# A change to a kernel

A Trainium2 kernel in raw Bass. Each change is traced through the code before it is run; then its result is given, and at the end why.

## The inputs

From the reference program:

~~~python
kernel_name = 'mk_gnn_ffn_d4_gnn_r16_ae2ca6'
~~~

The reference program's inputs, by name, type and shape:

~~~text
x: float32 [3125, 256]
src: int32 [100000]
dst: int32 [100000]
edge_attr_2: float32 [100000, 2]
edge_attr_3: float32 [100000, 3]
edge_weight: float32 [100000]
L0_gnn_W: float32 [256, 256]
L0_gnn_b: float32 [256]
L0_gnn_W1: float32 [256, 256]
L0_gnn_b1: float32 [256]
L0_gnn_W2: float32 [256, 256]
L0_gnn_b2: float32 [256]
L0_ffn_router_w: float32 [8, 256]
L0_ffn_w1: float32 [8, 256, 256]
L0_ffn_b1: float32 [8, 256]
L0_ffn_w2: float32 [8, 256, 256]
L0_ffn_b2: float32 [8, 256]
L1_gnn_W_forward: float32 [64, 256]
L1_gnn_W_reverse: float32 [64, 256]
L1_gnn_attn_forward: float32 [1, 4, 64]
L1_ffn_Wr: float32 [256, 8]
L1_ffn_br: float32 [8]
L1_ffn_ln_g: float32 [8, 256]
L1_ffn_ln_b: float32 [8, 256]
L1_ffn_W1: float32 [8, 256, 1024]
L1_ffn_b1: float32 [8, 1024]
L1_ffn_W2: float32 [8, 1024, 256]
L1_ffn_b2: float32 [8, 256]
L2_gnn_W: float32 [256, 256]
L2_gnn_a_src: float32 [8, 32]
L2_gnn_a_dst: float32 [8, 32]
L2_gnn_edge_W: float32 [256, 3]
L2_gnn_edge_b: float32 [256]
L2_gnn_bias: float32 [256]
L2_ffn_Wg: float32 [8, 256]
L2_ffn_bg: float32 [8]
L2_ffn_W1: float32 [8, 1024, 256]
L2_ffn_b1: float32 [8, 1024]
L2_ffn_W2: float32 [8, 256, 1024]
L2_ffn_b2: float32 [8, 256]
L3_gnn_W: float32 [3, 256, 256]
L3_gnn_b: float32 [3, 256]
L3_ffn_gate_w: float32 [256, 8]
L3_ffn_gate_b: float32 [8]
L3_ffn_w1: float32 [8, 256, 1024]
L3_ffn_b1: float32 [8, 1024]
L3_ffn_w2: float32 [8, 1024, 256]
L3_ffn_b2: float32 [8, 256]
~~~

## The kernel

This version passes the check below. Parts that the changes do not touch are left out, as marked.

~~~python
import math
from contextlib import ExitStack
import numpy as np
import concourse.bass as bass
from concourse import mybir
F32 = mybir.dt.float32
BF16 = mybir.dt.bfloat16
I32 = mybir.dt.int32
ALU = mybir.AluOpType
ACT = mybir.ActivationFunctionType
AX = mybir.AxisListType
P = 128
N = 3125
D = 256
KD = D // P
NB = -(-N // P)
# ... lines 17 to 26 stand in the diff
HEADS1, F1 = 4, 64
HEADS2, F2 = 8, 32
UN = 5
CT = 5
CH = CT * P
CHUNKS = NB // CT
HALF = CH // 2
BANK = (0, 1, 2, 3, 1)
CAPACITY = max(1, math.ceil(1.25 * N / EXPERTS))
BIG = 1.0e30
# ... lines 37 to 41 left out
RB = {"L1": 304, "L2": 312, "L3": 320}
PARAMS = 328
class Phase:
    def __init__(self, nc, label):
        self.nc, self.label, self.stack, self.sems = nc, label, ExitStack(), []
    def sem(self, name):
        s = self.stack.enter_context(self.nc.semaphore(f"{self.label}_{name}"))
        self.sems.append(s)
        return s
# ... lines 51 to 56 left out
                def _(pool):
                    for s in self.sems:
                        pool.sem_clear(s)
        self.stack.close()
        return False
class Steps:
    def __init__(self, eng, sem):
        self.eng, self.sem, self.base, self.n = eng, sem, 0, 0
    def at(self, base):
        self.base, self.n = base, 0
    def then(self, ins):
        ins.then_inc(self.sem, 1)
        self.n += 1
        self.eng.wait_ge(self.sem, self.base + self.n)
def cols(t, start, count):
    return t[:, bass.ds(start, count)]
def view3(ap, b):
# ... lines 74 to 79 stand in the diff
            (S.ends_d, 1, S.sorted_d, RW, S.raw_d), (S.ends_s, 0, S.sorted_s, 4, S.raw_s))):
        tag = "sd"[which]
        endi = A[:, 0:2 * EC].bitcast(I32)
        bini = A[:, 2 * EC:3 * EC].bitcast(I32)
        binf = A[:, 3 * EC:4 * EC]
        ones = A[:, 4 * EC:5 * EC]
        mask = A[:, 5 * EC:6 * EC]
        cum = A[:, 6 * EC:7 * EC]
        prod = A[:, 7 * EC:8 * EC]
        slot = H[:, 0:EC]
        sloti = H[:, EC:2 * EC].bitcast(I32)
# ... lines 91 to 102 left out
        rec = S.CW[:, 0:EC * width]
        rec3 = view3(rec, width)
        pad = S.T[:, 0:NT * width // 2]
        with Phase(nc, f"rank{tag}") as ph:
            s_load, s_pad, s_fill = ph.sem("edges_loaded"), ph.sem("pad_record_made"), ph.sem("pads_stored")
            s_dve, s_tot, s_cum = ph.sem("vector_step"), ph.sem("totals_ready"), ph.sem("prefix_ready")
            s_iota = ph.sem("tile_numbers")
            with nc.Block() as block:
# ... lines 111 to 121 left out
                def _(pool):
                    pool.iota(tiln.bitcast(I32), [[1, NT]], base=0, channel_multiplier=0).then_inc(s_iota, 1)
                @block.vector
                def _(dve):
# ... lines 126 to 189 left out
                    st.at(third + NB - 1)
                    st.then(dve.tensor_copy(ends, tilf[0:1, :]))
                @block.tensor
                def _(pe):
# ... lines 194 to 231 stand in the diff
        with nc.Block() as block:
            @block.sync
            def _(sp):
                sp.dma_start(S.rec_d, S.sorted_d[0:P * NT, :].rearrange("(p t) w -> p (t w)", p=P)).then_inc(s_load, 16)
                sp.dma_start(S.rec_s, S.sorted_s[0:P * NT, :].rearrange("(p t) w -> p (t w)", p=P)).then_inc(s_load, 16)
                sp.wait_ge(s_load, 32)
def degrees(nc, S):
    rec = view3(S.rec_s, 4)
# ... lines 240 to 242 left out
    with Phase(nc, "degree") as ph:
        s_tile, s_hot, s_mm, s_dve = (ph.sem(n) for n in ("tiles_spread", "one_hots_made", "tiles_multiplied", "vector_step"))
        s_row, s_deg, s_root = ph.sem("tile_row_ready"), ph.sem("degrees_ready"), ph.sem("roots_ready")
        with nc.Block() as block:
# ... lines 247 to 278 left out
            def _(act):
                act.wait_ge(s_deg, 1)
                act.activation(S.dinv, S.dinv, ACT.Sqrt).then_inc(s_root, 1)
                act.activation(S.out_norm, S.out_norm, ACT.Sqrt).then_inc(s_root, 1)
            @block.tensor
            def _(pe):
                pe.sem_inc(s_mm, 4)
# ... lines 286 to 289 left out
                def tile(b, t, start, stop):
                    pe.wait_ge(s_hot, t + 1)
                    pe.matmul(S.ps[:, 2, 0:2 * NB], row[:, b, :], hit[:, b, :],
                              start=start, stop=stop).then_inc(s_mm, 1)
                for b in range(4):
                    tile(b, b, b == 0, False)
                with pe.Fori(1, NT // 4 - 1) as i:
                    for b in range(4):
# ... lines 298 to 314 stand in the diff
    with nc.Block() as block:
        @block.vector
        def _(dve):
            dve.memset(S.A, 0.0)
def aggregate(nc, S, label, rec, width, ends, weighted):
    clear_accumulator(nc, S)
    G = S.T[:, 0:U * D].rearrange("p (b n) -> p b n", b=U)
    IB = S.T[:, U * D:U * D + U].bitcast(I32)
    hot = S.T[:, U * D + U:U * D + U + 4 * P].rearrange("p (b n) -> p b n", b=4)
# ... lines 324 to 339 stand in the diff
                def add(i, b):
                    t = i * U + b
                    dve.wait_ge(s_mm, t + U + 1)
                    n = dve.value_load(ends[0:1, bass.ds(t, 1)], min_val=0, max_val=NB - 1)
                    a = S.A[:, bass.ds(n * AW, D)]
# ... lines 345 to 358 stand in the diff
                with pe.Fori(0, LOOPS) as i:
                    for b in range(U):
                        pe.wait_ge(s_rows[b], gathered + i * 16 + 16)
                        pe.wait_ge(s_hot, i * U + b + 1)
# ... lines 363 to 395 stand in the diff
    allmax = S.T[:, 5 * NT + 4:5 * NT + 8]
    neg = S.T[:, 5 * NT + 8:5 * NT + 12]
    with Phase(nc, "l1softmax") as ph:
        s_dve, s_top, s_all, s_neg, s_exp = (ph.sem(n) for n in ("vector_step", "partition_maxima", "maxima", "negated", "exponentials"))
        with nc.Block() as block:
            @block.vector
            def _(dve):
# ... lines 403 to 408 left out
                dve.tensor_reduce(top, C3[:, :, 0:4].rearrange("p t n -> p n t"), AX.X, ALU.max).then_inc(s_top, 1)
# ... lines 410 to 414 left out
            def _(pool):
                pool.wait_ge(s_top, 1)
                pool.partition_all_reduce(allmax, top, P, S.RMAX).then_inc(s_all, 1)
            @block.scalar
            def _(act):
                act.wait_ge(s_neg, 1)
                for h in range(HEADS1):
                    act.activation(C3[:, :, h:h + 1], C3[:, :, h:h + 1], ACT.Exp, bias=neg[:, h:h + 1]).then_inc(s_exp, 1)
# ... lines 423 to 467 stand in the diff
                                      spread(m[:, b % 4, :].unsqueeze(1), [P, HEADS1, F1]),
                                      spread(p, [P, HEADS1, F1]), ALU.mult).then_inc(s_ready, 1)
                def add(i, b):
                    t = i * U + b
                    dve.wait_ge(s_mm, t + U + 1)
                    n = dve.value_load(S.ends_d[0:1, bass.ds(t, 1)], min_val=0, max_val=NB - 1)
                    a = S.A[:, bass.ds(n * AW, AW)]
# ... lines 475 to 488 stand in the diff
                with pe.Fori(0, LOOPS) as i:
# ... lines 490 to 531 stand in the diff
            "logits_T", "logits_T_copied", "logits_spread", "tile_maxima", "logits_stored"))
# ... lines 533 to 544 stand in the diff
                dve.memset(negb, -BIG).then_inc(s_c, 1)
                dve.tensor_copy(idb, S.ident).then_inc(s_c, 1)
# ... lines 547 to 558 stand in the diff
                                      AX.X, ALU.add).then_inc(s_dots, 1)
                    dve.wait_ge(s_dots, t + 1)
                    dve.wait_ge(s_rows[b], gathered + i * 16 + 16)
                    dve.tensor_tensor(dots[:, j, :], dots[:, j, :], G[:, b, :], ALU.add).then_inc(s_sum, 1)
                    dve.wait_ge(s_sum, t + 1)
                    dve.wait_ge(s_store, t + 1)
                    dve.tensor_tensor(al[:, j, :], dots[:, j, :], ps[:, 2 + j, D:AW], ALU.add).then_inc(s_al, 1)
                def maxima(i, b):
                    t, j = i * U + b, b % 2
                    dve.wait_ge(s_spread, t + 1)
                    dve.tensor_reduce(tm[:, j, :], ps[:, 4 + 2 * j:6 + 2 * j, :].rearrange("p k (h n) -> p (k h) n", h=4),
# ... lines 570 to 580 stand in the diff
                pe.wait_ge(s_w, 16)
# ... lines 582 to 624 stand in the diff
                    act.wait_ge(s_enc, t + 1)
                    act.activation(enc[:, j, :], ps[:, j, 2 * P:2 * P + D], ACT.Relu).then_inc(s_relu, 1)
# ... lines 627 to 636 stand in the diff
            @block.vector
            def _(dve):
                st = Steps(dve, s_dve)
                tmp = S.T[:, 0:NT * 4]
                for part in (C[:, 0:NT * 4], C[:, NT * 4:NT * 8], M):
                    v = tmp[:, 0:part.shape[-1]]
                    st.then(dve.tensor_scalar(v, part, 0.2, None, ALU.mult))
                    st.then(dve.tensor_tensor(part, part, v, ALU.max))
def attend_nodes(nc, S):
# ... lines 646 to 667 stand in the diff
                    dve.wait_ge(s_m, t + 1)
                    dve.tensor_tensor(z[:, j, :], cols(C, t * 8, 8), ps[:, 2 + j, 0:8],
                                      ALU.subtract).then_inc(s_z, 1)
                def weigh(i, b):
                    t, j = i * U + b, b % 2
                    dve.wait_ge(s_ex, t + 1)
                    dve.wait_ge(s_rows[b], gathered + i * 16 + 16)
# ... lines 675 to 678 left out
                def add(i, b):
                    t = i * U + b
                    dve.wait_ge(s_mm, t + U + 1)
                    n = dve.value_load(S.ends_d[0:1, bass.ds(t, 1)], min_val=0, max_val=NB - 1)
                    a = S.A[:, bass.ds(n * AW, AW)]
# ... lines 684 to 698 stand in the diff
                    n = pe.value_load(S.ends_d[0:1, bass.ds(t, 1)], min_val=0, max_val=NB - 1)
                    pe.matmul(ps[:, 2 + j, 0:8], hotT[:, j, :], cols(M, n * 8, 8),
                              start=True, stop=True).then_inc(s_m, 1)
# ... lines 702 to 712 stand in the diff
                    t, j = i * U + b, b % 2
                    act.wait_ge(s_tr, t + 1)
                    act.copy(hotT[:, j, :], ps[:, j, 0:P]).then_inc(s_hotT, 1)
                def exps(i, b):
# ... lines 717 to 724 stand in the diff
    tmp, tmp2 = S.T[:, 200:200 + NB], S.T[:, 240:240 + NB]
    with Phase(nc, label) as ph:
        s_stat, s_dve, s_var, s_root = (ph.sem(n) for n in ("tile_stats", "vector_step", "variances", "roots"))
        with nc.Block() as block:
            @block.vector
            def _(dve):
                with dve.Fori(0, NB) as t:
                    dve.bn_stats(cols(stats, t * 6, 6), cols(S.X, t * D, D)).then_inc(s_stat, 1)
# ... lines 733 to 742 left out
                dve.tensor_scalar(tmp2, tmp, EPS, None, ALU.add).then_inc(s_var, 1)
# ... lines 744 to 752 left out
            def _(act):
                for n in range(1 + again):
                    act.wait_ge(s_var, n + 1)
                    act.activation(S.inv2, tmp2, ACT.Sqrt).then_inc(s_root, 1)
def project(nc, S, label, scratch, prepare, prepare_steps, width, weights, finish, finish_steps,
            stores=(), keep=None, loads=(), out_width=AW):
    take = buffers(scratch)
    rows, rowsT, out = take(UN, D), take(UN, D), take(UN, out_width)
    ps = S.ps
# ... lines 762 to 765 left out
        s_rows, s_tr, s_rowsT, s_prod, s_out, s_fin, s_prep = (ph.sem(n) for n in (
            "rows_ready", "transposed", "transposed_copied", "multiplied", "finished", "finish_step", "prepare_step"))
# ... lines 768 to 851 left out
def moe_prepare(nc, S, layer, residual=False):
# ... lines 853 to 855 left out
    bias = S.PRM[:, RB[layer]:RB[layer] + EXPERTS] if layer in RB else None
# ... lines 857 to 876 left out
    take = buffers(S.H)
# ... lines 878 to 884 left out
        s_dve, s_exp, s_in, s_chosen, s_count = (ph.sem(x) for x in ("vector_step", "exponentials", "shifted", "chosen", "counts"))
# ... lines 886 to 945 left out
            def _(act):
                act.wait_ge(s_in, 1) if layer in ("L0", "L1", "L2", "L3") else None
                if layer == "L2":
                    act.activation(v2, v2, ACT.Exp).then_inc(s_exp, 1)
                else:
                    act.activation(prob, work, ACT.Exp).then_inc(s_exp, 1)
            @block.tensor
            def _(pe):
                if layer == "L3":
                    pe.wait_ge(s_chosen, 1)
                    pe.matmul(S.ps[:, 0, 0:n], S.before, first, start=True, stop=True)
                    pe.matmul(S.ps[:, 1, 0:n], S.ones, first, start=True, stop=True).then_inc(s_count, 1)
def experts(nc, S, layer, hidden, func, w1, w2, b2, target):
    MT = hidden // P
# ... lines 960 to 967 left out
    ps = S.ps
    per_expert = CHUNKS * CT
    with Phase(nc, f"{layer}experts") as ph:
        s_w = [ph.sem(f"weights_{q}") for q in range(2)]
        s_x, s_h, s_hT, s_y, s_yb, s_add = (ph.sem(x) for x in ("scaled_tokens", "hidden", "hidden_T", "outputs", "biased", "added"))
        with nc.Block() as block:
# ... lines 974 to 1028 left out
            def _(dve):
                dve.sem_inc(s_yb, 2)
                dve.sem_inc(s_add, 1)
                with dve.Fori(0, EXPERTS // 2) as pair:
                    for q in range(2):
                        def scale(c):
                            for k in range(KD):
                                col = (pair * 2 + q) * KD + k
                                last = dve.tensor_scalar(xe[:, k, :], x3[:, k, bass.ds(c * CH, CH)],
# ... lines 1038 to 1056 left out
def build(nc, a, out):
# ... lines 1058 to 1060 left out
    S.sorted_d = dram("edges_by_destination", (P * NT + EC, RW))
    S.sorted_s = dram("edges_by_source", (P * NT + EC, 4))
    S.rows256 = dram("node_rows_256", (NP, D))
    S.rows128 = dram("node_rows_128", (NP, P))
    S.rows8 = dram("node_rows_8", (NP, 8))
    S.in_ends, S.raw_d, S.raw_s, S.in_edge_w = a["ends"], a["records_d"], a["records_s"], a["edge_w"]
    with ExitStack() as ctx:
        def sb(name, width, dtype=F32, parts=P):
            return ctx.enter_context(nc.sbuf_tensor(name, [parts, width], dtype))[:, :]
        S.X, S.H, S.T = sb("X", NB * D), sb("H", NB * AW), sb("T", KD * NP)
# ... lines 1071 to 1076 stand in the diff
        (S.mean, S.rstd, S.rstd2, S.inv2, S.dinv, S.out_deg, S.out_norm, S.in_norm, S.both) = (
# ... lines 1078 to 1085 stand in the diff
    ownf = S.A[:, P + 1:P + 2]
    with Phase(nc, "start") as ph:
        s_load, s_iota, s_dve = ph.sem("loaded"), ph.sem("numbers"), ph.sem("vector_step")
        with nc.Block() as block:
            @block.sync
            def _(sp):
                sp.dma_start(S.X, a["x"]).then_inc(s_load, 16)
                sp.dma_start(S.PRM, a["params"]).then_inc(s_load, 16)
                sp.wait_ge(s_load, 32)
            @block.gpsimd
            def _(pool):
                pool.iota(numbers, [[1, P]], base=0, channel_multiplier=0).then_inc(s_iota, 1)
                pool.iota(own, [[0, 1]], base=0, channel_multiplier=1).then_inc(s_iota, 1)
# ... lines 1099 to 1139 left out
        s_load, s_mm, s_dve = ph.sem("loaded"), ph.sem("folded"), ph.sem("copied")
        with nc.Block() as block:
            @block.sync
            def _(sp):
                for dst, src in loads:
                    sp.dma_start(dst, src).then_inc(s_load, 16)
                sp.wait_ge(s_load, 16 * len(loads))
# ... lines 1147 to 1157 left out
            def _(dve):
                dve.wait_ge(s_mm, 1)
                first = min(at for _, _, at in pairs)
                dve.tensor_copy(W[:, :, first:width], S.ps[:, 0:KD, first:width]).then_inc(s_dve, 1)
                dve.wait_ge(s_dve, 1)
def second_graph(nc, S, a):
    layer_stats(nc, S, "L1gstats")
    width = P + 2 * HEADS1
# ... lines 1166 to 1179 left out
        s_dve, s_count, s_root = ph.sem("vector_step"), ph.sem("counts"), ph.sem("roots")
        with nc.Block() as block:
            @block.scalar
            def _(act):
                act.wait_ge(s_count, 1)
                act.activation(S.in_norm, S.in_norm, ACT.Sqrt).then_inc(s_root, 1)
            @block.vector
            def _(dve):
                st = Steps(dve, s_dve)
                count = view3(S.A, AW)[:, :, D + HEADS1:D + HEADS1 + 1].rearrange("p t a -> p (t a)")
                dve.tensor_scalar(S.in_norm, count, 1.0, None, ALU.max).then_inc(s_count, 1)
                dve.wait_ge(s_root, 1)
                st.then(dve.reciprocal(S.in_norm, S.in_norm))
def normalise_heads(nc, S, label, heads, guard, bias=None):
# ... lines 1194 to 1197 left out
        s_dve, s_load = ph.sem("vector_step"), ph.sem("bias_loaded")
        with nc.Block() as block:
            @block.sync
            def _(sp):
                if bias is not None:
                    sp.dma_start(brow, bias).then_inc(s_load, 16)
                    sp.wait_ge(s_load, 16)
# ... lines 1205 to 1222 left out
    width = D + 2 * HEADS2
    W = S.A[:, 4000:4000 + KD * width].rearrange("p (k n) -> p k n", k=KD)
    Wn = S.A[:, 4600:4600 + KD * D].rearrange("p (k n) -> p k n", k=KD)
    att = S.A[:, 5200:5200 + KD * 2 * HEADS2].rearrange("p (k n) -> p k n", k=KD)
# ... lines 1227 to 1240 left out
        s_dve, s_rows, s_store = ph.sem("vector_step"), ph.sem("rows"), ph.sem("stored")
        with nc.Block() as block:
            @block.vector
            def _(dve):
                Steps(dve, s_dve).then(dve.tensor_tensor(S.both, S.rstd, S.out_norm, ALU.mult))
                with dve.Fori(0, NB) as t:
                    dve.tensor_scalar(cols(S.H, t * D, D), cols(S.X, t * D, D), cols(S.mean, t, 1), cols(S.both, t, 1),
                                      ALU.subtract, ALU.mult).then_inc(s_rows, 1)
            @block.sync
            def _(sp):
                sp.wait_ge(s_rows, NB)
                sp.dma_start(S.rows256.rearrange("(t p) n -> p t n", p=P), view3(S.H[:, 0:NB * D], D)).then_inc(s_store, 16)
                sp.wait_ge(s_store, 16)
# ... lines 1254 to 1262 left out
        last = hop == 2
# ... lines 1264 to 1270 left out
        s_dve, s_out = ph.sem("vector_step"), ph.sem("stored")
        s_done = ph.sem("nodes_ready")
# ... lines 1273 to 1314 left out
def layout(v):
# ... lines 1316 to 1337 left out
    a["L1_W"] = np.concatenate([f32("L1_gnn_W_forward"), f32("L1_gnn_W_reverse")])
    a["L1_WT"], a["L1_attn"] = a["L1_W"].T, f32("L1_gnn_attn_forward")[0].T
    a["L2_W"], a["L2_WT"] = f32("L2_gnn_W"), f32("L2_gnn_W").T
    att = np.zeros((HEADS2, F2, 2, HEADS2), np.float32)
# ... lines 1342 to 1348 stand in the diff
        if n == 2:
            w1, w2 = w1.transpose(0, 2, 1), w2.transpose(0, 2, 1)
        a[f"L{n}_w1"], a[f"L{n}_w2"] = w1.reshape(EXPERTS * D, -1), w2.reshape(-1, D)
# ... lines 1352 to 1362 left out
~~~

## The check

Each version is built for the chip and then run in the instruction-level simulator with its race detector on. The run must end, and the outputs must be finite and agree with the reference within bounds. A version can fail by a data race, a semaphore race, a deadlock, NaN or inf, wrong values, a read of memory that it has not written, or a refusal by the build. The simulator fills memory that was never written with NaN and refuses most reads of bytes that still belong to an earlier tile.

## Change 1, to the kernel above

~~~diff
--- before.py
+++ after.py
@@ -17,10 +17,11 @@
 NP = NB * P
 E = 100000
 EC = -(-E // P)
-U = 8
+U = 16
 NT = -(-((E + NB * (P - 1)) // P) // U) * U
 LOOPS = NT // U
-GROUP = U // 2
+GROUP = 4
+UP = 8
 RW = 8
 AW = D + 8
 EXPERTS = 8
@@ -74,6 +75,9 @@
     return ap.rearrange("p (a b) -> p a b", b=b)
 def spread(ap, shape):
     return ap.to_broadcast(shape)
+def settle(pool, sem, count, S, scrap):
+    pool.wait_ge(sem, count)
+    pool.tensor_tensor(scrap, S.ones[:, 0:1], S.ones[:, 0:1], ALU.mult)
 def sort_edges(nc, S):
     A, H = S.A, S.H
     for which, (ends, key, table, width, load) in enumerate((
@@ -194,38 +198,41 @@
                     pe.wait_ge(s_tot, NB)
                     pe.matmul(S.ps[:, 0, 0:NB], S.before, tot, start=True, stop=True)
                     pe.matmul(S.ps[:, 1, 0:NB], S.ones, tot, start=True, stop=True).then_inc(s_cum, 1)
-        full = EC // U * U
+        full = EC // UP * UP
         with Phase(nc, f"place{tag}") as ph:
             s_out, so_far = S.records_stored, list(S.stored_so_far)
-            stage = S.T[:, 0:U * width]
-            slots = S.T[:, U * RW:U * RW + U].bitcast(I32)
+            s_staged, s_dve = ph.sem("records_staged"), ph.sem("scrap_ready")
+            stage = S.T[:, 0:UP * width]
+            slots = S.T[:, UP * RW:UP * RW + UP].bitcast(I32)
+            scrap = S.T[:, 100:101]
             with nc.Block() as block:
                 @block.gpsimd
                 def _(pool):
-                    def group(k, g, n, sent):
+                    def group(k, g, n, sent, staged):
                         if sent is not None:
                             for b in range(g * GROUP, g * GROUP + n):
                                 pool.wait_ge(s_out[b], so_far[b] + sent)
                         pool.tensor_copy(stage[:, g * GROUP * width:(g * GROUP + n) * width],
-                                         cols(rec, k * width, n * width))
-                        pool.tensor_copy(slots[:, g * GROUP:g * GROUP + n], cols(sloti, k, n))
-                        pool.drain()
+                                         cols(rec, k * width, n * width)).then_inc(s_staged, 1)
+                        pool.tensor_copy(slots[:, g * GROUP:g * GROUP + n], cols(sloti, k, n)).then_inc(s_staged, 1)
+                        settle(pool, s_staged, staged, S, scrap)
                         for b in range(g * GROUP, g * GROUP + n):
                             pool.indirect_dma_start(
                                 table, bass.IndirectOffsetOnAxis(ap=slots[:, b:b + 1], axis=0),
                                 stage[:, b * width:(b + 1) * width], None).then_inc(s_out[b], 16)
-                    for g in range(2):
-                        group(g * GROUP, g, GROUP, None)
-                    with pool.Fori(1, EC // U) as i:
-                        for g in range(2):
-                            group(i * U + g * GROUP, g, GROUP, i * 16)
+                    groups = UP // GROUP
+                    for g in range(groups):
+                        group(g * GROUP, g, GROUP, None, 2 * (g + 1))
+                    with pool.Fori(1, EC // UP) as i:
+                        for g in range(groups):
+                            group(i * UP + g * GROUP, g, GROUP, i * 16, (i * groups + g + 1) * 2)
                     rest = EC - full
-                    for g in range(2):
+                    for g in range(groups):
                         n = min(GROUP, rest - g * GROUP)
                         if n > 0:
-                            group(full + g * GROUP, g, n, EC // U * 16)
-                    for b in range(U):
-                        S.stored_so_far[b] += (EC // U + (b < rest)) * 16
+                            group(full + g * GROUP, g, n, EC // UP * 16, (EC // UP * groups + g + 1) * 2)
+                    for b in range(UP):
+                        S.stored_so_far[b] += (EC // UP + (b < rest)) * 16
                         pool.wait_ge(s_out[b], S.stored_so_far[b])
     with Phase(nc, "records") as ph:
         s_load = ph.sem("sorted_loaded")
@@ -298,17 +305,43 @@
                         tile(b, i * 4 + b, False, False)
                 for b in range(4):
                     tile(b, NT - 4 + b, False, b == 3)
-def gather(pool, rec, width, table, G, IB, s_rows, s_used):
+def gather(pool, S, rec, width, table, G, IB, s_rows, s_used, s_index):
     rec3 = view3(rec, width)
+    groups = U // GROUP
     with pool.Fori(0, LOOPS) as i:
-        for g in range(2):
+        for g in range(groups):
             pool.wait_ge(s_used, i * U + (g + 1) * GROUP)
             pool.tensor_copy(IB[:, g * GROUP:(g + 1) * GROUP].unsqueeze(2),
-                             rec3[:, bass.ds(i * U + g * GROUP, GROUP), 0:1])
-            pool.drain()
+                             rec3[:, bass.ds(i * U + g * GROUP, GROUP), 0:1]).then_inc(s_index, 1)
+            settle(pool, s_index, i * groups + g + 1, S, S.scrap)
             for b in range(g * GROUP, (g + 1) * GROUP):
                 pool.indirect_dma_start(G[:, b, :], None, table,
                                         bass.IndirectOffsetOnAxis(ap=IB[:, b:b + 1], axis=0)).then_inc(s_rows[b], 16)
+def pipeline(eng, *stages):
+    stages = sorted(stages, key=lambda s: -s[0])
+    for b in range(U):
+        for lag, stage in stages:
+            if b >= lag:
+                stage(0, b - lag)
+    with eng.Fori(1, LOOPS) as i:
+        for b in range(U):
+            for lag, stage in stages:
+                stage(i if b >= lag else i - 1, (b - lag) % U)
+    for b in range(stages[0][0]):
+        for lag, stage in stages:
+            if b < lag:
+                stage(LOOPS - 1, U + b - lag)
+def buffers(region):
+    at = [0]
+    def take(count, width, dtype=F32):
+        words = count * width * (2 if dtype == BF16 else 4) // 4
+        v = region[:, at[0]:at[0] + words]
+        at[0] += words
+        assert at[0] <= region.shape[-1]
+        if dtype != F32:
+            v = v.bitcast(dtype)
+        return v.rearrange("p (b n) -> p b n", b=count)
+    return take
 def word(rec, width, t, w, n=1):
     return view3(rec, width)[:, bass.ds(t, 1), w:w + n].rearrange("p a b -> p (a b)")
 def clear_accumulator(nc, S):
@@ -324,16 +357,16 @@
     with Phase(nc, label) as ph:
         s_rows, gathered = S.rows_gathered, S.gathered
         S.gathered += LOOPS * 16
+        s_index = ph.sem("indices_copied")
         s_hot, s_mm, s_acc = ph.sem("one_hot"), ph.sem("tiles_multiplied"), ph.sem("tiles_added")
         with nc.Block() as block:
             @block.gpsimd
             def _(pool):
-                gather(pool, rec, width, S.rows256, G, IB, s_rows, s_mm)
+                gather(pool, S, rec, width, S.rows256, G, IB, s_rows, s_mm, s_index)
             @block.vector
             def _(dve):
                 def one_hot(i, b):
                     t = i * U + b
-                    dve.wait_ge(s_mm, t + U - 3)
                     dve.tensor_scalar(hot[:, b % 4, :], S.iota, word(rec, width, t, 1),
                                       word(rec, width, t, 2) if weighted else None,
                                       ALU.is_equal, *([ALU.mult] if weighted else [])).then_inc(s_hot, 1)
@@ -345,14 +378,7 @@
                     dve.wait_ge(s_acc, t + 1)
                     dve.tensor_tensor(a, a, S.ps[:, b % 4, 0:D], ALU.add).then_inc(s_acc, 1)
                 dve.sem_inc(s_acc, 1)
-                with dve.Fori(0, LOOPS) as i:
-                    one_hot(i, 0)
-                    one_hot(i, 1)
-                    for b in range(2, U):
-                        one_hot(i, b)
-                        add(i, b - 2)
-                    add(i, U - 2)
-                    add(i, U - 1)
+                pipeline(dve, (0, one_hot), (3, add))
             @block.tensor
             def _(pe):
                 pe.sem_inc(s_mm, U)
@@ -363,33 +389,35 @@
                         pe.matmul(S.ps[:, b % 4, 0:D], hot[:, b % 4, :], G[:, b, :],
                                   start=True, stop=True).then_inc(s_mm, 1)
 def score_edges(nc, S):
-    G = S.T[:, 0:U * 8].rearrange("p (b n) -> p b n", b=U)
-    IB = S.T[:, 2 * U * 8:2 * U * 8 + U].bitcast(I32)
-    tmp = S.T[:, 256:256 + 2 * 32].rearrange("p (k b n) -> p k b n", k=2, b=U)
+    take = buffers(S.T)
+    G, IB = take(U, 8), take(1, U)[:, 0, :].bitcast(I32)
+    half = U // 2
+    tmp = [take(half, 4) for _ in range(4)]
     C3 = view3(S.C, 8)
     rec = view3(S.rec_d, RW)
     with Phase(nc, "l1score") as ph:
         s_rows, gathered = S.rows_gathered, S.gathered
         S.gathered += LOOPS * 16
+        s_index = ph.sem("indices_copied")
         s_done, s_dve = ph.sem("tiles_scored"), ph.sem("vector_step")
         with nc.Block() as block:
             @block.gpsimd
             def _(pool):
                 pool.sem_inc(s_done, U)
-                gather(pool, S.rec_d, RW, S.rows8, G, IB, s_rows, s_done)
-            @block.vector
-            def _(dve):
-                st = Steps(dve, s_dve)
+                gather(pool, S, S.rec_d, RW, S.rows8, G, IB, s_rows, s_done, s_index)
+            @block.vector
+            def _(dve):
                 with dve.Fori(0, LOOPS) as i:
-                    st.at(i)
-                    for b in range(U):
-                        dve.wait_ge(s_rows[b], gathered + i * 16 + 16)
-                    dve.wait_ge(s_done, i * U + U)
-                    d0 = rec[:, bass.ds(i * U, U), 2:3]
-                    d1 = rec[:, bass.ds(i * U, U), 3:4]
-                    dve.tensor_tensor(tmp[:, 0], G[:, 0:U, 0:4], spread(d0, [P, U, 4]), ALU.mult)
-                    st.then(dve.tensor_tensor(tmp[:, 1], G[:, 0:U, 4:8], spread(d1, [P, U, 4]), ALU.mult))
-                    dve.tensor_tensor(C3[:, bass.ds(i * U, U), 0:4], tmp[:, 0], tmp[:, 1], ALU.add).then_inc(s_done, U)
+                    for h in range(2):
+                        for b in range(h * half, (h + 1) * half):
+                            dve.wait_ge(s_rows[b], gathered + i * 16 + 16)
+                        at, fwd, rev = i * U + h * half, tmp[2 * h], tmp[2 * h + 1]
+                        d0, d1 = rec[:, bass.ds(at, half), 2:3], rec[:, bass.ds(at, half), 3:4]
+                        dve.tensor_tensor(fwd, G[:, h * half:(h + 1) * half, 0:4], spread(d0, [P, half, 4]), ALU.mult)
+                        dve.tensor_tensor(rev, G[:, h * half:(h + 1) * half, 4:8], spread(d1, [P, half, 4]),
+                                          ALU.mult).then_inc(s_dve, 1)
+                        dve.wait_ge(s_dve, i * 2 + h + 1)
+                        dve.tensor_tensor(C3[:, bass.ds(at, half), 0:4], fwd, rev, ALU.add).then_inc(s_done, half)
     pen = S.T[:, 0:NT]
     lk = S.T[:, NT:NT + NT * 4].rearrange("p (t n) -> p t n", n=4)
     top = S.T[:, 5 * NT:5 * NT + 4]
@@ -423,45 +451,40 @@
                 act.wait_ge(s_exp, HEADS1)
 def attend_edges(nc, S):
     clear_accumulator(nc, S)
-    G = S.T[:, 0:U * P].rearrange("p (b n) -> p b n", b=U)
-    o = U * P
-    IB = S.T[:, o:o + U].bitcast(I32)
-    o += U
-    hot = S.T[:, o:o + 4 * P].rearrange("p (b n) -> p b n", b=4)
-    o += 4 * P
-    m0 = S.T[:, o:o + 4 * F1].rearrange("p (b n) -> p b n", b=4)
-    o += 4 * F1
-    m = S.T[:, o:o + 4 * F1].rearrange("p (b n) -> p b n", b=4)
-    o += 4 * F1
-    R = S.T[:, o:o + 4 * D].rearrange("p (b n) -> p b n", b=4)
+    take = buffers(S.T)
+    G, IB = take(U, P), take(1, U)[:, 0, :].bitcast(I32)
+    hot, m0, m, R = take(8, P), take(8, F1), take(4, F1), take(4, D)
     rec, C3 = S.rec_d, view3(S.C, 8)
     with Phase(nc, "l1attend") as ph:
         s_rows, gathered = S.rows_gathered, S.gathered
         S.gathered += LOOPS * 16
+        s_index = ph.sem("indices_copied")
         s_fwd, s_msg, s_ready, s_mm, s_acc = (ph.sem(n) for n in (
             "forward_scaled", "message", "rows_weighted", "tiles_multiplied", "tiles_added"))
         with nc.Block() as block:
             @block.gpsimd
             def _(pool):
-                gather(pool, rec, RW, S.rows128, G, IB, s_rows, s_mm)
+                gather(pool, S, rec, RW, S.rows128, G, IB, s_rows, s_mm, s_index)
             @block.scalar
             def _(act):
                 with act.Fori(0, LOOPS) as i:
                     for b in range(U):
                         t = i * U + b
                         act.wait_ge(s_rows[b], gathered + i * 16 + 16)
-                        act.wait_ge(s_mm, t + U - 3)
-                        act.activation(m0[:, b % 4, :], G[:, b, 0:F1], ACT.Copy,
+                        act.wait_ge(s_mm, t + U - 7)
+                        act.activation(m0[:, b % 8, :], G[:, b, 0:F1], ACT.Copy,
                                        scale=word(rec, RW, t, 2)).then_inc(s_fwd, 1)
             @block.vector
             def _(dve):
+                def one_hot(i, b):
+                    dve.tensor_scalar(hot[:, b % 8, :], S.iota, word(rec, RW, i * U + b, 1), None, ALU.is_equal)
+                def message(i, b):
+                    t = i * U + b
+                    dve.wait_ge(s_fwd, t + 1)
+                    dve.scalar_tensor_tensor(m[:, b % 4, :], G[:, b, F1:2 * F1], word(rec, RW, t, 3), m0[:, b % 8, :],
+                                             ALU.mult, ALU.add).then_inc(s_msg, 1)
                 def weigh(i, b):
                     t = i * U + b
-                    dve.wait_ge(s_mm, t + U - 3)
-                    dve.tensor_scalar(hot[:, b % 4, :], S.iota, word(rec, RW, t, 1), None, ALU.is_equal)
-                    dve.wait_ge(s_fwd, t + 1)
-                    dve.scalar_tensor_tensor(m[:, b % 4, :], G[:, b, F1:2 * F1], word(rec, RW, t, 3), m0[:, b % 4, :],
-                                             ALU.mult, ALU.add).then_inc(s_msg, 1)
                     dve.wait_ge(s_msg, t + 1)
                     p = C3[:, bass.ds(t, 1), 0:4].rearrange("p a h -> p (a h)").unsqueeze(2)
                     dve.tensor_tensor(R[:, b % 4, :].rearrange("p (h f) -> p h f", h=HEADS1),
@@ -475,14 +498,7 @@
                     dve.wait_ge(s_acc, t + 1)
                     dve.tensor_tensor(a, a, S.ps[:, b % 4, 0:AW], ALU.add).then_inc(s_acc, 1)
                 dve.sem_inc(s_acc, 1)
-                with dve.Fori(0, LOOPS) as i:
-                    weigh(i, 0)
-                    weigh(i, 1)
-                    for b in range(2, U):
-                        weigh(i, b)
-                        add(i, b - 2)
-                    add(i, U - 2)
-                    add(i, U - 1)
+                pipeline(dve, (0, one_hot), (1, message), (2, weigh), (5, add))
             @block.tensor
             def _(pe):
                 pe.sem_inc(s_mm, U)
@@ -490,42 +506,26 @@
                     for b in range(U):
                         t = i * U + b
                         pe.wait_ge(s_ready, t + 1)
-                        pe.matmul(S.ps[:, b % 4, 0:D], hot[:, b % 4, :], R[:, b % 4, :], start=True, stop=True)
-                        pe.matmul(S.ps[:, b % 4, D:AW], hot[:, b % 4, :],
+                        pe.matmul(S.ps[:, b % 4, 0:D], hot[:, b % 8, :], R[:, b % 4, :], start=True, stop=True)
+                        pe.matmul(S.ps[:, b % 4, D:AW], hot[:, b % 8, :],
                                   cols(S.C, t * 8, 8), start=True, stop=True).then_inc(s_mm, 1)
-def skewed(i, *stages):
-    for x in range(U + len(stages) - 1):
-        for lag, stage in reversed(list(enumerate(stages))):
-            if 0 <= x - lag < U:
-                stage(i, x - lag)
-def buffers(region):
-    at = [0]
-    def take(count, width, dtype=F32):
-        words = count * width * (2 if dtype == BF16 else 4) // 4
-        v = region[:, at[0]:at[0] + words]
-        at[0] += words
-        assert at[0] <= region.shape[-1]
-        if dtype != F32:
-            v = v.bitcast(dtype)
-        return v.rearrange("p (b n) -> p b n", b=count)
-    return take
 def edge_logits(nc, S):
     take = buffers(S.T)
     G, IB = take(U, 8), take(1, U)[:, 0, :].bitcast(I32)
-    hot, hotT, enc, prod = take(2, P), take(2, P), take(2, D), take(2, D)
-    att, attT, dots, al, tm = take(2, 4), take(2, P), take(2, 8), take(2, 8), take(2, 8)
-    alT, pen = take(2, P, BF16), take(4, P, BF16)
+    hot, hotT, enc, prod = take(4, P), take(2, P), take(2, D), take(2, D)
+    att, attT, dots, al, tm = take(2, 4 * GROUP), take(2, P), take(2, 8), take(2, 8), take(2, 8)
+    alT, pen = take(2, P, BF16), take(8, P, BF16)
     sel = take(8, P, BF16)[0:8]
     idb = take(1, P, BF16)[:, 0, :]
-    EW = take(1, D)[0:4, 0, :]
+    EW = take(GROUP, D)[0:4 * GROUP]
     negb = take(1, 2)[:, 0, 0:1]
     rec, C, M, ps = S.rec_d, S.C, S.M, S.ps
     with Phase(nc, "l2logits") as ph:
         s_rows, gathered = S.rows_gathered, S.gathered
         S.gathered += LOOPS * 16
+        s_index = ph.sem("indices_copied")
         s_c, s_w, s_used = ph.sem("constants"), ph.sem("edge_weights"), ph.sem("maxima")
-        s_hot, s_att, s_tr, s_hotT, s_attT, s_pen = (ph.sem(n) for n in (
-            "one_hot", "attributes", "transposed", "one_hot_T", "attributes_T", "push_down"))
+        s_hot, s_att, s_tr, s_hotT = (ph.sem(n) for n in ("one_hot", "attributes", "transposed", "one_hot_T"))
         s_dst, s_enc, s_relu = (ph.sem(n) for n in ("dst_rows", "encoded", "encoded_relu"))
         s_prod, s_dots, s_sum, s_al = (ph.sem(n) for n in ("product", "dots", "dots_and_src", "logits"))
         s_alT, s_alTs, s_spread, s_tm, s_store = (ph.sem(n) for n in (
@@ -533,12 +533,12 @@
         with nc.Block() as block:
             @block.sync
             def _(sp):
-                sp.dma_start(EW, S.in_edge_w).then_inc(s_w, 16)
+                sp.dma_start(EW.rearrange("p b n -> p (b n)"), S.in_edge_w).then_inc(s_w, 16)
                 sp.wait_ge(s_w, 16)
             @block.gpsimd
             def _(pool):
                 pool.sem_inc(s_used, U)
-                gather(pool, rec, RW, S.rows8, G, IB, s_rows, s_used)
+                gather(pool, S, rec, RW, S.rows8, G, IB, s_rows, s_used, s_index)
             @block.vector
             def _(dve):
                 dve.memset(M, -BIG).then_inc(s_c, 1)
@@ -547,12 +547,12 @@
                 dve.tensor_copy(sel, spread(S.ident[0:8, 0:8].unsqueeze(2), [8, 8, P])).then_inc(s_c, 1)
                 dve.wait_ge(s_c, 4)
                 def one_hot(i, b):
-                    dve.tensor_scalar(hot[:, b % 2, :], S.iota, word(rec, RW, i * U + b, 1), None,
+                    dve.tensor_scalar(hot[:, b % 4, :], S.iota, word(rec, RW, i * U + b, 1), None,
                                       ALU.is_equal).then_inc(s_hot, 1)
                 def logits(i, b):
                     t, j = i * U + b, b % 2
                     dve.wait_ge(s_dst, t + 1)
-                    dve.wait_ge(s_relu, t + 1)
+                    dve.wait_ge(s_relu, t + 3)
                     dve.tensor_tensor(prod[:, j, :], ps[:, 2 + j, 0:D], enc[:, j, :], ALU.mult).then_inc(s_prod, 1)
                     dve.wait_ge(s_prod, t + 1)
                     dve.tensor_reduce(dots[:, j, :], prod[:, j, :].rearrange("p (h f) -> p h f", h=HEADS2),
@@ -570,11 +570,11 @@
                                       AX.X, ALU.max).then_inc(s_tm, 1)
                     n = dve.value_load(S.ends_d[0:1, bass.ds(t, 1)], min_val=0, max_val=NB - 1)
                     v = cols(M, n * 8, 8)
-                    dve.wait_ge(s_tm, t + 1)
+                    dve.wait_ge(s_tm, t + 3)
                     dve.wait_ge(s_used, t + U)
                     dve.tensor_tensor(v, v, tm[:, j, :], ALU.max).then_inc(s_used, 1)
-                with dve.Fori(0, LOOPS) as i:
-                    skewed(i, one_hot, logits, maxima)
+                dve.sem_inc(s_tm, 2)
+                pipeline(dve, (0, one_hot), (3, logits), (6, maxima))
             @block.tensor
             def _(pe):
                 pe.wait_ge(s_c, 4)
@@ -582,43 +582,51 @@
                 def transposes(i, b):
                     t, j = i * U + b, b % 2
                     pe.wait_ge(s_hot, t + 1)
-                    pe.transpose(ps[:, j, 0:P], hot[:, j, :], S.ident)
-                    pe.wait_ge(s_att, t + 1)
-                    pe.transpose(ps[0:4, j, P:2 * P], att[:, j, :], S.ident).then_inc(s_tr, 1)
+                    pe.wait_ge(s_relu, t + 1)
+                    last = pe.transpose(ps[:, j, 0:P], hot[:, b % 4, :], S.ident)
+                    if b % GROUP == 0:
+                        pe.wait_ge(s_att, i * (U // GROUP) + b // GROUP + 1)
+                        last = pe.transpose(ps[0:4 * GROUP, j, P:2 * P], att[:, b // GROUP % 2, :], S.ident)
+                    last.then_inc(s_tr, 1)
                 def rows(i, b):
                     t, j = i * U + b, b % 2
-                    pe.wait_ge(s_attT, t + 1)
                     pe.wait_ge(s_hotT, t + 1)
-                    pe.matmul(ps[:, j, 2 * P:2 * P + D], attT[0:4, j, :], EW, start=True, stop=True).then_inc(s_enc, 1)
+                    pe.matmul(ps[:, j, 2 * P:2 * P + D], attT[0:4 * GROUP, b // GROUP % 2, :], EW[:, b % GROUP, :],
+                              start=True, stop=True).then_inc(s_enc, 1)
                     n = pe.value_load(S.ends_d[0:1, bass.ds(t, 1)], min_val=0, max_val=NB - 1)
                     pe.matmul(ps[:, 2 + j, 0:AW], hotT[:, j, :], S.H[:, bass.ds(n * AW, AW)],
                               start=True, stop=True).then_inc(s_dst, 1)
+                def turn_logits(i, b):
+                    t, j = i * U + b, b % 2
+                    pe.wait_ge(s_al, t + 1)
+                    pe.wait_ge(s_tm, t + 1)
+                    pe.transpose(ps[0:8, 4 + 2 * j, 0:P], al[:, j, :], S.ident).then_inc(s_alT, 1)
                 def spread_logits(i, b):
                     t, j = i * U + b, b % 2
-                    pe.wait_ge(s_al, t + 1)
-                    pe.wait_ge(s_pen, t + 1)
+                    pe.wait_ge(s_alTs, t + 1)
                     for k in range(2):
-                        pe.matmul(ps[:, 4 + 2 * j + k, :], idb, spread(pen[:, b % 4, :].unsqueeze(1), [P, 4, P]),
+                        pe.matmul(ps[:, 4 + 2 * j + k, :], idb, spread(pen[:, b % 8, :].unsqueeze(1), [P, 4, P]),
                                   start=True, stop=False)
-                    pe.transpose(ps[0:8, 2 + j, 3 * P:4 * P], al[:, j, :], S.ident).then_inc(s_alT, 1)
-                    pe.wait_ge(s_alTs, t + 1)
                     for h in range(HEADS2):
                         last = pe.matmul(ps[:, 4 + 2 * j + h // 4, (h % 4) * P:(h % 4 + 1) * P], sel[:, h, :],
                                          alT[0:8, j, :], start=False, stop=(h % 4 == 3))
                     last.then_inc(s_spread, 1)
-                with pe.Fori(0, LOOPS) as i:
-                    skewed(i, transposes, rows, spread_logits)
+                pipeline(pe, (1, transposes), (2, rows), (4, turn_logits), (5, spread_logits))
             @block.scalar
             def _(act):
                 act.sem_inc(s_store, 2)
+                act.sem_inc(s_relu, 2)
                 act.wait_ge(s_c, 4)
+                def attributes(i, b):
+                    if b % GROUP == 0:
+                        act.copy(att[:, b // GROUP % 2, :].rearrange("p (b w) -> p b w", b=GROUP),
+                                 view3(rec, RW)[:, bass.ds(i * U + b, GROUP), 4:8]).then_inc(s_att, 1)
                 def copies(i, b):
                     t, j = i * U + b, b % 2
-                    act.copy(att[:, j, :], word(rec, RW, t, 4, 4)).then_inc(s_att, 1)
                     act.wait_ge(s_tr, t + 1)
-                    act.copy(attT[0:4, j, :], ps[0:4, j, P:2 * P]).then_inc(s_attT, 1)
-                    act.activation(pen[:, b % 4, :], ps[:, j, 0:P], ACT.Identity,
-                                   bias=negb, scale=BIG).then_inc(s_pen, 1)
+                    if b % GROUP == 0:
+                        act.copy(attT[0:4 * GROUP, b // GROUP % 2, :], ps[0:4 * GROUP, j, P:2 * P])
+                    act.activation(pen[:, b % 8, :], ps[:, j, 0:P], ACT.Identity, bias=negb, scale=BIG)
                     act.copy(hotT[:, j, :], ps[:, j, 0:P]).then_inc(s_hotT, 1)
                 def relu(i, b):
                     t, j = i * U + b, b % 2
@@ -627,10 +635,9 @@
                 def store(i, b):
                     t, j = i * U + b, b % 2
                     act.wait_ge(s_alT, t + 1)
-                    act.copy(alT[0:8, j, :], ps[0:8, 2 + j, 3 * P:4 * P]).then_inc(s_alTs, 1)
+                    act.copy(alT[0:8, j, :], ps[0:8, 4 + 2 * j, 0:P]).then_inc(s_alTs, 1)
                     act.copy(cols(C, t * 8, 8), al[:, j, :]).then_inc(s_store, 1)
-                with act.Fori(0, LOOPS) as i:
-                    skewed(i, copies, relu, store)
+                pipeline(act, (0, attributes), (1, copies), (2, relu), (4, store))
     with Phase(nc, "l2leaky") as ph:
         s_dve = ph.sem("vector_step")
         with nc.Block() as block:
@@ -646,22 +653,23 @@
     clear_accumulator(nc, S)
     take = buffers(S.T)
     G, IB = take(U, D), take(1, U)[:, 0, :].bitcast(I32)
-    hot, hotT, z, ex, R = take(4, P), take(2, P), take(2, 8), take(4, 8), take(2, D)
+    hot, hotT, z, ex, R = take(8, P), take(2, P), take(2, 8), take(4, 8), take(2, D)
     rec, C, M, ps = S.rec_d, S.C, S.M, S.ps
     with Phase(nc, "l2attend") as ph:
         s_rows, gathered = S.rows_gathered, S.gathered
         S.gathered += LOOPS * 16
+        s_index = ph.sem("indices_copied")
         s_hot, s_tr, s_hotT, s_m, s_z, s_ex, s_R, s_mm, s_acc = (ph.sem(n) for n in (
             "one_hot", "transposed", "one_hot_T", "maxima", "shifted", "exponentials", "rows_weighted",
             "tiles_multiplied", "tiles_added"))
         with nc.Block() as block:
             @block.gpsimd
             def _(pool):
-                gather(pool, rec, RW, S.rows256, G, IB, s_rows, s_mm)
+                gather(pool, S, rec, RW, S.rows256, G, IB, s_rows, s_mm, s_index)
             @block.vector
             def _(dve):
                 def one_hot(i, b):
-                    dve.tensor_scalar(hot[:, b % 4, :], S.iota, word(rec, RW, i * U + b, 1), None,
+                    dve.tensor_scalar(hot[:, b % 8, :], S.iota, word(rec, RW, i * U + b, 1), None,
                                       ALU.is_equal).then_inc(s_hot, 1)
                 def shift(i, b):
                     t, j = i * U + b, b % 2
@@ -684,15 +692,14 @@
                     dve.wait_ge(s_acc, t + 1)
                     dve.tensor_tensor(a, a, ps[:, 4 + b % 4, 0:AW], ALU.add).then_inc(s_acc, 1)
                 dve.sem_inc(s_acc, 1)
-                with dve.Fori(0, LOOPS) as i:
-                    skewed(i, one_hot, shift, weigh, add)
+                pipeline(dve, (0, one_hot), (3, shift), (4, weigh), (6, add))
             @block.tensor
             def _(pe):
                 pe.sem_inc(s_mm, U)
                 def transposes(i, b):
                     t, j = i * U + b, b % 2
                     pe.wait_ge(s_hot, t + 1)
-                    pe.transpose(ps[:, j, 0:P], hot[:, b % 4, :], S.ident).then_inc(s_tr, 1)
+                    pe.transpose(ps[:, j, 0:P], hot[:, b % 8, :], S.ident).then_inc(s_tr, 1)
                 def maxima(i, b):
                     t, j = i * U + b, b % 2
                     pe.wait_ge(s_hotT, t + 1)
@@ -702,11 +709,10 @@
                 def products(i, b):
                     t, j = i * U + b, b % 2
                     pe.wait_ge(s_R, t + 1)
-                    pe.matmul(ps[:, 4 + b % 4, 0:D], hot[:, b % 4, :], R[:, j, :], start=True, stop=True)
-                    pe.matmul(ps[:, 4 + b % 4, D:AW], hot[:, b % 4, :], ex[:, b % 4, :],
+                    pe.matmul(ps[:, 4 + b % 4, 0:D], hot[:, b % 8, :], R[:, j, :], start=True, stop=True)
+                    pe.matmul(ps[:, 4 + b % 4, D:AW], hot[:, b % 8, :], ex[:, b % 4, :],
                               start=True, stop=True).then_inc(s_mm, 1)
-                with pe.Fori(0, LOOPS) as i:
-                    skewed(i, transposes, maxima, products)
+                pipeline(pe, (1, transposes), (2, maxima), (5, products))
             @block.scalar
             def _(act):
                 def copies(i, b):
@@ -717,8 +723,7 @@
                     t, j = i * U + b, b % 2
                     act.wait_ge(s_z, t + 1)
                     act.activation(ex[:, b % 4, :], z[:, j, :], ACT.Exp).then_inc(s_ex, 1)
-                with act.Fori(0, LOOPS) as i:
-                    skewed(i, copies, exps)
+                pipeline(act, (1, copies), (3, exps))
 def layer_stats(nc, S, label, again=False):
     stats = S.T[:, 0:NB * 6]
     s3 = view3(stats, 6)
@@ -1071,6 +1076,7 @@
         S.A, S.CW, S.rec_d = sb("A", NB * AW), sb("CW", 8192), sb("rec_d", NT * RW)
         S.rec_s, S.C = S.CW[:, 0:NT * 4], S.CW[:, 0:NT * 8]
         S.ends_d, S.ends_s = sb("ends_d", NT, I32, 1), sb("ends_s", NT, I32, 1)
+        S.scrap = sb("scrap", 1)
         S.PRM, S.M = sb("PRM", PARAMS), sb("M", NB * HEADS2)
         S.iota, S.ident, S.before, S.ones = sb("iota", P), sb("ident", P), sb("before", P), sb("ones", P)
         S.logits, S.comb = sb("logits", NB * EXPERTS), sb("comb", NB * EXPERTS)
@@ -1078,8 +1084,8 @@
             sb(name, NB) for name in ("mean", "rstd", "rstd2", "inv2", "dinv", "out_deg", "out_norm", "in_norm", "both"))
         S.ps = ctx.enter_context(nc.psum_tensor("ps", [P, 8, 512], F32))[:, :, :]
         S.rows_gathered = [ctx.enter_context(nc.semaphore(f"rows_gathered_{b}")) for b in range(U)]
-        S.gathered, S.stored_so_far = 0, [0] * U
-        S.records_stored = [ctx.enter_context(nc.semaphore(f"records_stored_{b}")) for b in range(U)]
+        S.gathered, S.stored_so_far = 0, [0] * UP
+        S.records_stored = [ctx.enter_context(nc.semaphore(f"records_stored_{b}")) for b in range(UP)]
         program(nc, S, a, out)
 def start(nc, S, a):
     numbers, own = S.A[:, 0:P].bitcast(I32), S.A[:, P:P + 1].bitcast(I32)
@@ -1342,7 +1348,10 @@
     for h in range(HEADS2):
         att[h, :, 0, h], att[h, :, 1, h] = f32("L2_gnn_a_dst")[h], f32("L2_gnn_a_src")[h]
     a["L2_att"] = att.reshape(D, 2 * HEADS2)
-    a["edge_w"] = np.concatenate([f32("L2_gnn_edge_W").T, f32("L2_gnn_edge_b")[None]])
+    edge_w = np.zeros((GROUP, 4, GROUP, D), np.float32)
+    for n in range(GROUP):
+        edge_w[n, :3, n], edge_w[n, 3, n] = f32("L2_gnn_edge_W").T, f32("L2_gnn_edge_b")
+    a["edge_w"] = edge_w.reshape(4 * GROUP, GROUP * D)
     a["L3_W"] = f32("L3_gnn_W").reshape(3 * D, D)
     for n in range(4):
         w1, w2 = f32(f"L{n}_ffn_{'W1' if n in (1, 2) else 'w1'}"), f32(f"L{n}_ffn_{'W2' if n in (1, 2) else 'w2'}")
~~~

### Trace

1. Hunks in order.
   - Constants: U 8→16, GROUP fixed at 4, UP=8. NT and LOOPS follow.
   - `settle`: a Pool wait plus a one-column multiply into a scrap column.
   - `place`: UP slots, `s_staged`, scrap at `S.T[:,100:101]`, drain removed.
   - `gather`: four groups of 4, `s_index`, `S.scrap`, drain removed.
   - `pipeline` added, `buffers` moved, `skewed` removed.
   - `aggregate`: `one_hot` loses its `s_mm` wait; add lags by 3.
   - `score_edges`: halves of 8, four tmps, `s_done` wait removed.
   - `attend_edges`: hot and m0 have 8 slots; lags 0,1,2,5.
   - `edge_logits`: attributes by fours, block-diagonal EW, `s_attT` and `s_pen` removed, logit transpose moved to bank 4+2j, new lags.
   - `attend_nodes`: hot 8, new lags.
   - Allocation: `S.scrap`, 16 gather semaphores, 8 store semaphores. Layout: `edge_w` is 16×1024.

2. Sizes. (100000+25·127)//128 = 806, so NT = 816 and LOOPS = 51. The region `S.T` has 2·3200 = 6400 words. `aggregate` uses 4096+16+512 = 4624. `attend_edges` uses 2048+16+1024+512+256+1024 = 4880. `edge_logits` uses about 4514. `attend_nodes` uses 4096+16+1024+256+16+32+512 = 5952. `S.C` needs 6528 of CW's 8192. Printed SBUF tensors come to about 44,018 words, 176,072 bytes, well under the 208 KiB the Trainium skill gives as usable. Rank-phase views of NT width are left out.

3. `place`. EC = 782, full = 776, rest = 6. Does `staged` match? The prologue waits for 2 and 4; i=1 waits for 6 and 8; i=96 for 386 and 388; the rest for 390 and 392 with n=4 and n=2. Each group adds two increments. Stage occupies columns 0–63, slots 64–71, scrap 100: disjoint. The Trainium skill requires a Pool completion wait where another core's output is read; `pool.wait_ge(sem, count)` stands before the indirect DMA, so the drain is replaced by a wait that covers both copies. Slot reuse still waits on `s_out[b]`.

4. `gather`. `s_index` waits are i·4+g+1, one increment per group. With i=1, g=0 the wait is `s_used` ≥ 20 = 16+4, so tiles 0–3 are consumed before IB and G are rewritten. Those tiles waited for their rows, so the old DMA has finished reading IB. Each row semaphore has one DMA in flight. `S.ones` is already an operand in `rank`; `S.scrap` is only written. Pool tensor_tensor on two SBUF columns is legal.

5. `pipeline` indexing. With lag 3: the prologue does tiles 0–12 at b=3..15; i=1, b=0 calls stage(0,13); i=50, b=15 calls stage(50,12); the drain calls 13, 14, 15 of i=50. Every tile occurs once and in order; deeper lags run first within a step.

6. `aggregate`. Does removal of `dve.wait_ge(s_mm, t + U - 3)` expose `hot[t%4]`? At step t, `add(t-3)` comes first and waits for s_mm ≥ t+U-2, hence product t-3, and so t-4, is done. At t=4, `add(1)` has waited. Bank t%4 needs `add(t-4)` finished: `add(t-3)` waits on `s_acc` for exactly that, and PE waits for the later `s_hot`. Closed.

7. `score_edges`. `s_done` starts at 16 and rises by 8. Group waits for i=1 are 20, 24 (met at 24), 28, 32 (met at 32). `s_dve` waits are 2i+h+1. Could the next trip overwrite `fwd` of half h while the old add reads it? The other half's `rev` is issued after that add and its `s_dve` count is waited for before the next trip; the engine is strict FIFO per the Trainium skill. `rev` also covers `fwd` before the add, being later in that queue. No hazard is left.

8. `attend_edges`. DVE step t: add(t-5), weigh(t-2), message(t-1), one_hot(t). R[(t-2)%4] was read by product t-6, and add(t-5) has waited for product t-5. m[(t-1)%4] was read by weigh(t-5), which precedes product t-5. hot's old reader is product t-8. On ACT, `s_mm` ≥ t+U-7 means product t-8 done, covering m0. message sees gathered rows through `s_fwd`, since ACT waited on `s_rows`. For product t into bank t%4, weigh(t) follows add(t-3), which waited for add(t-4). ACT at t=8 needs tile 0, reached by DVE step 2: no cycle.

9. `edge_logits`, banks. Transposes(t) waits `s_relu` ≥ t+1; with the initial 2 that is relu(t-2), the last reader of bank j. rows(t) writes bank 2+j: PE runs turn_logits(t-2) earlier in that step, waiting `s_al`, so logits(t-2) has read it. turn_logits(t) waits `s_tm` ≥ t+1, i.e. reduce(t-2) done, freeing banks 4+2j and 5+2j. spread_logits waits `s_alTs`, so ACT has read the transposed logits before start=True rewrites the bank. The start=False products then add onto the pen seeds.

10. `edge_logits`, SBUF slots. hot[x%4]: logits(x-3) waits `s_dst`, beyond transpose x-4. hotT: relu(t-1) waits enc(t-1), which PE issues after dst(t-2), and matmuls complete in order per the Trainium skill. enc[j]: enc(t) follows turn_logits(t-2). pen is written before hotT and before store(t) on ACT, so `s_alTs` covers it; its old reader spread(t-8) is long past. alT: turn(t) follows spread(t-1). attT is rewritten at t+8, after relu(t+6). att is rewritten after copies(t+7) saw `s_tr`. al: `s_store` ≥ t+1 means store(t-2).

11. Attributes. att column b·4+w meets EW row n·4+w; `edge_w[n,:,n]` is nonzero only for its own block, so `EW[:, b % GROUP, :]` picks that tile. att [128,16] transposes to [16,128]; the product is 16-deep into 256 columns. `s_att` waits are 4i+b//4+1. Legal and arithmetically the same.

12. `edge_logits`, cycles? PE step t+1 needs ACT step t (store t-4) and the start of DVE step t+1 (maxima t-5). That needs PE step t (spread t-5). DVE logits(t-3) in step t needs PE and ACT step t-1. Each edge points backwards, so it advances, prologue included.

13. `attend_nodes`. hotT: exps(t-2) before copies(t) implies maxima(t-2). Bank j: maxima(t-1) waits for copies(t-1). Bank 2+j: copies(t) comes after shift(t-2) through `s_z`. z: weigh(t-1) waits for exps(t-1) before shift(t). ex: shift(t) follows add(t-3), beyond product t-4. R: weigh(t) follows add(t-2). Banks 4..7: add(t-2) waits for add(t-3). ACT's waits on `s_tr` and `s_z` refer to the same step, DVE's and PE's waits to earlier steps, so none cycle.

14. Remaining. `skewed` looped over U, whereas `project` uses UN; its body is left out. The unrolled code holds more `value_load` registers; the Trainium skill does not say how many fit.

15. Weighing: no fault follows from the printed lines. The riskiest access is PE rewriting bank 2+j in rows(t), closed by `pe.wait_ge(s_al, t + 1)` in the earlier turn_logits. A pass is forecast, with residual doubt about registers and unseen uses of U.

Verdict before the run: it passes the check (chance of passing: 77 in 100).

### Result

The version passed the check.

## Why change 1 passed

A near version failed with a data race:

~~~text
RaceCondition: Single-core race (core 0)
WRITE(T) without proper synchronization with prior op WRITE(T) which is DVE instruction #9793, but this WRITE is only synchronized with DVE instructions through #9792.
Prior Instruction I-9692 : DVE TensorScalarPtr out=[dt.float32@T_set+144:[[6400, 128], [1, 128]]] in=[dt.float32@iota_set:[[128, 128], [1, 128]], dt.float32@rec_d_set+1:[[6528, 128], [1, 1]]] op0=AluOpType.is_equal reverse0=False op1=AluOpType.bypass reverse1=False apply_transpose=False is_tensor_scalar_addr=False is_scalar_tensor_tensor=False is_tensor_tensor_scan=False negate_second_output=False  update:S[l2logits_one_hot]++1
[cut]
~~~

From that version to this one:

~~~diff
--- before.py
+++ after.py
@@ -513,5 +513,5 @@
     take = buffers(S.T)
     G, IB = take(U, 8), take(1, U)[:, 0, :].bitcast(I32)
-    hot, hotT, enc, prod = take(2, P), take(2, P), take(2, D), take(2, D)
+    hot, hotT, enc, prod = take(4, P), take(2, P), take(2, D), take(2, D)
     att, attT, dots, al, tm = take(2, 4 * GROUP), take(2, P), take(2, 8), take(2, 8), take(2, 8)
     alT, pen = take(2, P, BF16), take(8, P, BF16)
@@ -548,10 +548,10 @@
                 dve.wait_ge(s_c, 4)
                 def one_hot(i, b):
-                    dve.tensor_scalar(hot[:, b % 2, :], S.iota, word(rec, RW, i * U + b, 1), None,
+                    dve.tensor_scalar(hot[:, b % 4, :], S.iota, word(rec, RW, i * U + b, 1), None,
                                       ALU.is_equal).then_inc(s_hot, 1)
                 def logits(i, b):
                     t, j = i * U + b, b % 2
                     dve.wait_ge(s_dst, t + 1)
-                    dve.wait_ge(s_relu, t + 1)
+                    dve.wait_ge(s_relu, t + 3)
                     dve.tensor_tensor(prod[:, j, :], ps[:, 2 + j, 0:D], enc[:, j, :], ALU.mult).then_inc(s_prod, 1)
                     dve.wait_ge(s_prod, t + 1)
@@ -583,5 +583,6 @@
                     t, j = i * U + b, b % 2
                     pe.wait_ge(s_hot, t + 1)
-                    last = pe.transpose(ps[:, j, 0:P], hot[:, j, :], S.ident)
+                    pe.wait_ge(s_relu, t + 1)
+                    last = pe.transpose(ps[:, j, 0:P], hot[:, b % 4, :], S.ident)
                     if b % GROUP == 0:
                         pe.wait_ge(s_att, i * (U // GROUP) + b // GROUP + 1)
@@ -615,4 +616,5 @@
             def _(act):
                 act.sem_inc(s_store, 2)
+                act.sem_inc(s_relu, 2)
                 act.wait_ge(s_c, 4)
                 def attributes(i, b):
~~~

The easiest place to break is the reuse of `hot` in `edge_logits`. On DVE, from step 3 on, `logits(t-3)` runs before `one_hot(t)` and waits for `s_dst` of tile t-3. On PE, `rows(t-3)` is issued before `transposes(t-2)`, so that wait covers the transposes only through t-3. With `hot[:, b % 4, :]` the slot's old tile is t-4; its transpose waited for its `s_hot`, so old write and old read are both ordered.

The near version used `hot[:, b % 2, :]`. The old tile is then t-2, whose `transposes(t-2)` nothing has waited for. The message agrees: the prior op is an `is_equal` one-hot at `T_set+144`, and 144 = 128 words of `G` + 16 of `IB`, the first `hot` slot. Its input `rec_d_set+1` is word 1 of tile 0, so it is the prologue's first `one_hot`. The message says the new write is synchronized only through the DVE instruction before that one. The second instruction is cut; with two slots the next writer of these bytes is tile 2's `one_hot`, at a step where no `logits` has run yet and DVE has waited only for `s_c`.

The rule is from code and message: an SBUF slot of such a rotating buffer may be rewritten only once its last writer and reader are ordered before the rewrite by a wait or an explicit drain. The `s_relu` lines also differ; the message does not test them. PE already waited, in `rows(t-1)`, for a copy that ACT issues after `relu(t-2)`; the explicit wait names that order. Its effect alone was not run.

The trace in hindsight. The forecast was right. Step 10 decided it: "logits(x-3) waits `s_dst`, beyond transpose x-4" is the ordering that two slots lacked; the wait reaches transpose x-3, so four slots leave one tile to spare. Step 7 has one false phrase: the other half's `rev` count is "waited for before the next trip". That holds for h=0; for h=1 the covering wait is in the next trip's h=0 part, still before h=1's buffers are rewritten, so the closure stands. Recounts agree: 44,018 words, 4514 and 5952 words of `S.T`, staged waits 386 to 392. Step 14's doubts about registers and unseen uses of U rested on left-out lines or a guess; the build and simulator pass settles them there, not for the chip.

To carry over. When stage lags of a software pipeline are changed, recount for each rotating buffer which tile's last reader the writer has actually waited for, using each engine's order within a step, and compare that with the slot count.
